# A change to a kernel

A Trainium2 kernel in Tile. Each change is traced through the code before it is run; then its result is given, and at the end why.

## The inputs

From the reference program:

~~~python
kernel_name = 'mk_xattn_seq_d2_seqx_r2_c9be3d'
~~~

The reference program's inputs, by name, type and shape:

~~~text
x: float32 [8, 100, 512]
ctx_1024: float32 [8, 722, 512]
L0_xattn_wq: float32 [512, 512]
L0_xattn_bq: float32 [512]
L0_xattn_wk: float32 [512, 512]
L0_xattn_bk: float32 [512]
L0_xattn_wv: float32 [512, 512]
L0_xattn_bv: float32 [512]
L0_xattn_wo: float32 [512, 512]
L0_xattn_bo: float32 [512]
L0_xattn_ln1_g: float32 [512]
L0_xattn_ln1_b: float32 [512]
L0_xattn_ln2_g: float32 [512]
L0_xattn_ln2_b: float32 [512]
L0_xattn_w1: float32 [512, 2048]
L0_xattn_b1: float32 [2048]
L0_xattn_w2: float32 [2048, 512]
L0_xattn_b2: float32 [512]
L1_xattn_Wq: float32 [512, 1024]
L1_xattn_Wk: float32 [512, 1024]
L1_xattn_Wv: float32 [512, 1024]
L1_xattn_Wfc: float32 [1024, 512]
L1_xattn_gamma: float32 [512]
L1_xattn_beta: float32 [512]
~~~

## The kernel

This version passes the check below. Parts that the changes do not touch are left out, as marked.

~~~python
from contextlib import ExitStack
import concourse.bass as bass
# ... lines 3 to 8 stand in the diff
AF = mybir.ActivationFunctionType
ALU = mybir.AluOpType
AX = mybir.AxisListType
B, SQ, SK, E, FF = 8, 100, 722, 512, 2048
KC = E // 128
HALF = SK // 2
NCH = 6
ROWS = [128, 128, 128, 128, 128, SK - 640]
SQP = 112
TERMS = ((0, 0), (0, 1), (1, 0))
@with_exitstack
def xattn_kernel(
    ctx: ExitStack, tc: tile.TileContext,
    x, cx, wq, bq, wk, bk, wv, bv, wo, bo, g1, b1ln, g2, b2ln, w1, b1, w2, b2,
    Wq, Wk, Wv, Wfc, gamma, beta, out,
):
# ... lines 25 to 45 stand in the diff
        counters[name] = i + 1
# ... lines 47 to 53 stand in the diff
    bqc = cols(bq, KC, "bqc")
    bkc = cols(bk, KC, "bkc")
    bvc = cols(bv, KC, "bvc")
    def psum(shape=(128, 512)):
        return ps_p.tile(list(shape), F32, tag="pp", name="pp")
    def small(n=1, dt=F32, tag="sm"):
        return pool.tile([128, n], dt, tag=f"{tag}{n}", name=f"{tag}{n}", bufs=4)
    def pow2(s, inv, u, k, n):
        t = small(n, I32, "pa")
        nc.vector.tensor_single_scalar(t, u.bitcast(I32), 23, ALU.logical_shift_right)
        t2 = small(n, I32, "pb")
        nc.vector.tensor_scalar(t2, t, 1, None, ALU.add)
        nc.vector.tensor_single_scalar(t, t2, 1, ALU.logical_shift_right)
        nc.vector.tensor_scalar(t2, t, -1, 205 - k, ALU.mult, ALU.add)
        nc.vector.tensor_single_scalar(s.bitcast(I32), t2, 23, ALU.logical_shift_left)
        if inv is not None:
            nc.vector.tensor_scalar(t, t2, -1, 254, ALU.mult, ALU.add)
            nc.vector.tensor_single_scalar(inv.bitcast(I32), t, 23, ALU.logical_shift_left)
    def rsqrt(v, eps, n, p=128, scale=1.0):
        a = small(n, tag="ra")
        nc.vector.tensor_scalar(a[:p], v, eps, None, ALU.add)
        i = small(n, I32, "ri")
        nc.vector.tensor_single_scalar(i[:p], a[:p].bitcast(I32), 1, ALU.logical_shift_right)
        yi = small(n, I32, "ry")
        nc.vector.tensor_scalar(yi[:p], i[:p], -1, 0x5F3759DF, ALU.mult, ALU.add)
        nc.vector.tensor_scalar(a[:p], a[:p], -0.5, None, ALU.mult)
        y = yi.bitcast(F32)
        for it in range(3):
            t = small(n, tag="rt")
            nc.vector.tensor_tensor(t[:p], y[:p], y[:p], ALU.mult)
            nc.vector.tensor_tensor(t[:p], t[:p], a[:p], ALU.mult)
            y2 = small(n, tag="rz")
            nc.vector.scalar_tensor_tensor(y2[:p], t[:p], 1.5, y[:p], ALU.add, ALU.mult)
            y = y2
        if scale != 1.0:
            nc.vector.tensor_scalar(y[:p], y[:p], scale, None, ALU.mult)
        return y
    def colsum(src, n, p=128):
        ps = psum()
        nc.tensor.matmul(out=ps[:, :n], lhsT=ones[:p, :], rhs=src, start=True, stop=True)
        return ps[:, :n]
    def split(hi, lo, src):
# ... lines 96 to 165 stand in the diff
    W1S = dram.tile([FF // 128, 128, KC, 2, 128], F16, name="W1S")
    W2S = dram.tile([FF // 128, 128, 2, E], F16, name="W2S")
    WQS = dram.tile([8, 128, KC, 2, 128], F16, name="WQS")
    WFS = dram.tile([8, 128, 2, E], F16, name="WFS")
    X1 = dram.tile([B, SQ, E], F32, name="X1")
    X2 = dram.tile([B, SQ, E], F32, name="X2")
    def nat():
        return pool.tile([128, E], F32, tag="nat", name="nat", bufs=4)
# ... lines 174 to 182 stand in the diff
        return t
    ucol = const.tile([128, B], F32, name="ucol")
    ctxT = {}
# ... lines 186 to 192 stand in the diff
            for c in range(3 * g, 3 * g + 3):
                n = ROWS[c]
                t = nat()
                nc.sync.dma_start(out=t[:n], in_=cx[b, c * 128 : c * 128 + n, :])
                st = small(6, tag="st")
                nc.vector.bn_stats(st[:n], t[:n])
                nc.vector.bn_aggr(mv[:n, c, :], st[:n])
                ts.append(t)
            rs = rsqrt(mv[:, 3 * g : 3 * g + 3, 1], 1e-5, 3, scale=XS)
# ... lines 202 to 208 stand in the diff
            if g == 1:
                m2 = small(6, tag="m2")
                nc.vector.tensor_tensor(m2, mv[:, :, 0], mv[:, :, 0], ALU.mult)
                nc.vector.tensor_tensor(m2, m2, mv[:, :, 1], ALU.add)
                nc.vector.tensor_reduce(ucol[:, b : b + 1], m2, AX.X, ALU.max)
        return [(2.0, lambda g=g: group(g)) for g in range(2)]
    sc1 = const.tile([128, B], F32, name="sc1")
    isc1 = const.tile([128, B], F32, name="isc1")
    def ctx_scales():
        ps = colsum(ucol, B)
        u = small(B)
        nc.vector.tensor_scalar(u, ps, float(E), None, ALU.mult)
        pow2(sc1, isc1, u, 8, B)
# ... lines 222 to 233 stand in the diff
            m = (n + 15) // 16 * 16
            nc.sync.dma_start_transpose(T[:, :, c * 128 : c * 128 + m], h[:m])
        return [(0.7, lambda c=c: chunk(c)) for c in range(NCH)]
    Vt, KSt, QSt = {}, {}, {}
    def unit_of(u):
        return (0, u, 0) if u < B else (1, (u - B) // 2, (u - B) % 2)
    w1res = {}
    def proj_v(u):
        L, b, hf = unit_of(u)
        def chunk(c):
            if c == 0:
                Vt[u] = pool.tile([128, NCH, 1024], F16, tag="V", name="V")
# ... lines 246 to 261 left out
        L, b, hf = unit_of(u)
        if L == 0:
            q = pool.tile([128, 16, SQ], F16, tag="QS", name="QS")
# ... lines 265 to 269 left out
            q = pool.tile([128, 16, SQ], F16, tag="QS", name="QS").rearrange("p (t h) q -> p t h q", t=2)
# ... lines 271 to 277 left out
    def proj_k(u):
        L, b, hf = unit_of(u)
        kn = {}
        def piece(oc, j):
            w = w0["k"] if L == 0 else w1res["k", hf]
            T = ctxT[L, b]
            if j == 0:
                kn[oc] = pool.tile([128, 2, SK], F16, tag="KN", name="KN", bufs=2)
            K = kn[oc]
            ps = psum()
            sl = slice(j * HALF, (j + 1) * HALF)
            for i, (a, w_) in enumerate(TERMS):
                for kc in range(KC):
                    nc.tensor.matmul(
# ... lines 292 to 298 stand in the diff
                nc.scalar.copy(K[:, 0, sl], ps[:, :HALF])
                nc.vector.tensor_tensor(K[:, 1, sl], ps[:, :HALF], K[:, 0, sl], ALU.subtract)
            if j == 1:
                stack(oc)
        def stack(oc):
            K = kn[oc]
            if L == 0:
                KSt[u, oc] = KS = pool.tile([128, 4, SK], F16, tag="KS", name="KS", bufs=4)
# ... lines 307 to 311 left out
            else:
                if oc % 2 == 0:
                    KSt[u, oc // 2] = pool.tile([128, 4, SK], F16, tag="KS", name="KS", bufs=4)
                KS = KSt[u, oc // 2]
                for j in range(2):
                    for t in range(2):
                        nc.sync.dma_start(
                            out=KS[64 * t : 64 * t + 64, 2 * (oc % 2) + j, :], in_=K[64 * j : 64 * j + 64, t, :])
            if oc == 3:
# ... lines 321 to 327 stand in the diff
        KS, q = KSt[u, h // 4], QSt[u]
        for j in range(2):
            sl = slice(j * HALF, (j + 1) * HALF)
            if L == 0:
                nc.tensor.matmul(out=S[:SQ, j, :HALF], lhsT=q[:, h, :], rhs=KS[:, h % 4, sl], start=True, stop=True)
            else:
                for t in range(2):
                    nc.tensor.matmul(
# ... lines 336 to 347 stand in the diff
        p16 = ring("p16", P16)
        if h % 2 == 0:
            nc.vector.tensor_copy(p16[:SQ, 0, :SK], P)
        else:
# ... lines 352 to 356 left out
    def head_back(u, h, pt):
        L, b, hf = unit_of(u)
# ... lines 359 to 372 left out
        else:
            V = Vt[u].rearrange("p c (h t d) -> p c h t d", t=2, d=64)
# ... lines 375 to 380 left out
        if j == 7:
            finish_o(u, h // 8)
    def finish_o(u, g):
        L, b, hf = unit_of(u)
# ... lines 385 to 397 stand in the diff
    def to_T(src, dst, s=None):
        o = ring("ohl", OHL)
        if s is None:
            split(o[:SQ, :E], o[:SQ, E:], src)
        else:
            nc.vector.tensor_scalar(o[:SQ, :E], src, s, None, ALU.mult)
            nc.vector.scalar_tensor_tensor(o[:SQ, E:], src, s, o[:SQ, :E], ALU.mult, ALU.subtract)
# ... lines 405 to 411 stand in the diff
        n = KC * len(u_list)
        for k in range(n):
            w = wst().rearrange("p (t n) -> p t n", t=2)
            nc.sync.dma_start(out=w, in_=scr[k])
            OT = OTt[u_list[k // KC]]
# ... lines 417 to 422 left out
    invo = const.tile([128, 1], F32, name="invo")
    yT, hT, acc, x2T = {}, {}, {}, {}
    def mean_rs(src, eps, scale=1.0):
        st = small(6, tag="st")
        nc.vector.bn_stats(st[:SQ], src)
        mv = small(2, tag="mv")
        nc.vector.bn_aggr(mv[:SQ], st[:SQ])
        return mv, rsqrt(mv[:SQ, 1:2], eps, 1, SQ, scale)
    def post0(b):
        def fn():
            xb = xs()
            nc.sync.dma_start(out=xb, in_=x[b])
            nc.gpsimd.tensor_tensor(xb, xb, boB, ALU.add)
            ps = project_out([b], WOS)
            x1 = xs()
            nc.vector.scalar_tensor_tensor(x1, ps[:SQ], invo[:SQ], xb, ALU.mult, ALU.add)
# ... lines 439 to 448 stand in the diff
    def ffn(p):
        def norm(j):
            b = 2 * p + j
            acc[b] = a0 = xs()
            nc.sync.dma_start(out=a0, in_=X1[b])
            mv, rs = mean_rs(a0, 1e-5, XS)
# ... lines 455 to 466 stand in the diff
            for i, (a, w_) in enumerate(TERMS):
                for kc in range(KC):
# ... lines 469 to 506 stand in the diff
            ps = psum()
            for i, (a, w_) in enumerate(TERMS):
                for kc in range(KC):
# ... lines 510 to 524 stand in the diff
        def fn():
            xb = xs()
            nc.sync.dma_start(out=xb, in_=X2[b])
            ps = project_out([B + 2 * b, B + 2 * b + 1], WFS)
# ... lines 529 to 531 left out
            nc.vector.scalar_tensor_tensor(y, ps[:SQ], s[:SQ], xb, ALU.mult, ALU.add)
            mv, rs = mean_rs(y, 1e-6)
            nc.vector.tensor_scalar(y, y, mv[:SQ, 0:1], rs[:SQ], ALU.subtract, ALU.mult)
            nc.gpsimd.tensor_tensor(y, y, brow(gamma), ALU.mult)
# ... lines 536 to 687 stand in the diff
                for i, (a, w_) in enumerate(TERMS):
                    for kc in range(KC):
                        nc.tensor.matmul(
# ... lines 691 to 698 stand in the diff
    def merge(lists):
        items = []
        for li, (lo, l) in enumerate(lists):
            tot = sum(c for c, _ in l) or 1.0
            a = 0.0
            for c, f in l:
                items.append((lo + (1.0 - lo) * a / tot, li, lo, c, f))
                a += c
        items.sort(key=lambda t: (t[0], t[1]))
        return [(lo, c, f) for _, _, lo, c, f in items]
# ... lines 709 to 718 stand in the diff
    for u in range(NU):
        if u + 1 < NU:
            fill[u].append(proj_v(u + 1) + proj_k(u + 1))
        if u + 2 < B:
# ... lines 723 to 727 left out
    def after_heads(u, l):
        start[u, len(fill[u])] = 0.4 if u >= B else 0.25
        fill[u].append(l)
    for b in range(B):
        after_heads(b + 1, post0(b))
# ... lines 733 to 755 stand in the diff
        nh = 16 if u < B else 8
        fl = merge([(start.get((u, i), 0.0), f) for i, f in enumerate(fill[u])])
        tot = sum(c for _, c, _ in fl) or 1.0
# ... lines 759 to 779 left out
def kernel(**inputs):
# ... lines 781 to 787 left out
    for name in _INS:
        a = _np.ascontiguousarray(inputs[name])
        arrays[f"in_{name}_dram"] = a
        args.append(nc.dram_tensor(f"in_{name}_dram", a.shape, _mybir.dt.from_np(a.dtype), kind="ExternalInput").ap())
    for i, (shape, dtype) in enumerate(_OUTS):
        dt = _mybir.dt.from_np(_np.dtype(dtype))
        args.append(nc.dram_tensor(f"out_{i}_dram", shape, dt, kind="ExternalOutput").ap())
# ... lines 795 to 799 left out
~~~

## The check

Each version is built for the chip and then run in the instruction-level simulator with its race detector on. The run must end, and the outputs must be finite and agree with the reference within bounds. A version can fail by a data race, a semaphore race, a deadlock, NaN or inf, wrong values, a read of memory that it has not written, or a refusal by the build. The simulator fills memory that was never written with NaN and refuses most reads of bytes that still belong to an earlier tile. Tile gives a tile its slot at its first write; tiles of one tag take their slots in the order in which the code first writes them, while other ready work may be reordered; a deadlock over slots is found when the kernel is built.

## Change 1, to the kernel above

~~~diff
--- before.py
+++ after.py
@@ -3,6 +3,7 @@
 import concourse.tile as tile
 from concourse import mybir
 from concourse._compat import with_exitstack
+from concourse.masks import make_identity
 F32 = mybir.dt.float32
 F16 = mybir.dt.float16
 I32 = mybir.dt.int32
@@ -25,21 +26,30 @@
     nc = tc.nc
     const = ctx.enter_context(tc.tile_pool(name="const", bufs=1))
     pool = ctx.enter_context(tc.tile_pool(name="work", bufs=2))
+    setup = ExitStack()
+    sp = setup.enter_context(tc.tile_pool(name="setup", bufs=1))
     dram = ctx.enter_context(tc.tile_pool(name="scratch", bufs=1, space=bass.MemoryType.DRAM))
     ps_s = ctx.enter_context(tc.tile_pool(name="ps_s", bufs=2, space=bass.MemoryType.PSUM))
-    ps_o = ctx.enter_context(tc.tile_pool(name="ps_o", bufs=2, space=bass.MemoryType.PSUM))
-    ps_p = ctx.enter_context(tc.tile_pool(name="ps_p", bufs=2, space=bass.MemoryType.PSUM))
+    ps_o = ctx.enter_context(tc.tile_pool(name="ps_o", bufs=1, space=bass.MemoryType.PSUM))
+    ps_p = ctx.enter_context(tc.tile_pool(name="ps_p", bufs=3, space=bass.MemoryType.PSUM))
     ones = const.tile([128, 128], F32, name="ones")
     nc.vector.memset(ones, 1.0)
-    def ptile(shape, name, dt=F16):
-        t = const.tile(shape, dt, name=name)
-        nc.gpsimd.memset(t, 0.0)
-        return t
-    hl5 = [ptile([128, 2 * E], f"hl5_{i}") for i in range(2)]
-    mvt = [ptile([128, NCH, 2], f"mv_{i}", F32) for i in range(2)]
-    P16 = [ptile([SQP, 2, 768], f"p16_{i}") for i in range(2)]
-    PT = [ptile([128, 12, 128], f"pt_{i}") for i in range(3)]
-    OHL = [ptile([SQP, 2 * E], f"ohl_{i}") for i in range(2)]
+    ident = const.tile([128, 128], F32, name="ident")
+    make_identity(nc, ident)
+    mvt = [const.tile([128, NCH, 2], F32, name=f"mv_{i}") for i in range(2)]
+    for t in mvt:
+        nc.vector.memset(t, 0.0)
+    P16 = [const.tile([SQP, 2, 768], F16, name=f"p16_{i}") for i in range(2)]
+    PT = [const.tile([128, 12, 128], F16, name=f"pt_{i}") for i in range(3)]
+    OHL = [const.tile([SQP, 2 * E], F16, name=f"ohl_{i}") for i in range(2)]
+    def clear_padding():
+        for t in P16:
+            nc.gpsimd.memset(t[96:SQP], 0.0)
+            nc.gpsimd.memset(t[:, :, SK:768], 0.0)
+        for t in PT:
+            nc.gpsimd.memset(t[:, :, SQP:128], 0.0)
+        for t in OHL:
+            nc.gpsimd.memset(t[96:SQP], 0.0)
     counters = {}
     def ring(name, tiles):
         i = counters.get(name, 0)
@@ -47,7 +57,7 @@
         return tiles[i % len(tiles)]
     def cols(ap, n, name):
         t = const.tile([128, n], F32, name=name)
-        nc.sync.dma_start(out=t, in_=ap.rearrange("(c p) -> p c", p=128))
+        nc.scalar.dma_start(out=t, in_=ap.rearrange("(c p) -> p c", p=128))
         return t
     g1c = cols(g1, KC, "g1c")
     b1lc = cols(b1ln, KC, "b1lc")
@@ -96,70 +106,63 @@
         nc.vector.tensor_copy(hi, src)
         nc.gpsimd.tensor_tensor(lo, src, hi, ALU.subtract)
     XS = 4.0
-    SQS = const.tile([128, 4, 16], F32, name="sqs")
-    wcols = {}
-    def scale_cols(name):
-        t = const.tile([128, 2], F32, name=f"sc_{name}")
-        wcols[name] = t
-        return t
-    def junk():
-        return pool.tile([128, 512], F16, tag="junk", name="junk", bufs=1)
-    def sumsq(dst, raw, scale=1.0):
-        nc.scalar.activation(junk(), raw, AF.Square, scale=scale, accum_out=dst)
-    def bias_cols(dst, raws, bcol, add):
-        n = dst.shape[1]
+    SC = const.tile([128, 2, 17], F32, name="SC")
+    IO, I1, I2, IQ, IK, IV, IF = 0, 1, 5, 9, 11, 13, 15
+    def junk(n=512):
+        return pool.tile([128, n], F16, tag="junk", name="junk", bufs=1)
+    def weighted_rows(raw, c):
+        acc = pool.tile([128, E], F32, tag="nat", name="nat", bufs=4)
+        nc.vector.tensor_scalar(acc, raw[:, 0, :], c[:, 0:1], None, ALU.mult)
+        for kc in range(1, KC):
+            nc.vector.scalar_tensor_tensor(acc, raw[:, kc, :], c[:, kc : kc + 1], acc, ALU.mult, ALU.add)
+        return acc
+    def bias_cols(dst, raw, bcol, add):
+        acc = weighted_rows(raw, bcol)
         ps = psum()
-        for oc in range(n):
-            for kc in range(KC):
-                nc.tensor.matmul(
-                    out=ps[:, oc : oc + 1], lhsT=raws[kc][:, oc * 128 : (oc + 1) * 128],
-                    rhs=bcol[:, kc : kc + 1], start=(kc == 0), stop=(kc == KC - 1))
-        nc.vector.tensor_tensor(dst, ps[:, :n], add, ALU.add)
-    raw0 = {}
-    for name, w, tag, shape in (("k", wk, "V", [128, NCH * 1024]), ("v", wv, "V", [128, NCH * 1024]),
-                                ("q", wq, "ctxT", [128, 8 * 800])):
-        t = pool.tile(shape, F16, tag=tag, name=f"raw_{name}")
-        r = t[:, 0 : 2 * KC * E].bitcast(F32).rearrange("p (c n) -> p c n", c=KC)
-        nc.sync.dma_start(out=r, in_=w.rearrange("(c p) n -> p c n", p=128))
-        raw0[name] = r
-    bias0 = {}
-    u0 = const.tile([128, 3, 2, KC], F32, name="u0")
-    for i, (name, bc) in enumerate((("q", bqc), ("k", bkc), ("v", bvc))):
+        nc.tensor.matmul(out=ps, lhsT=ones, rhs=acc, start=True, stop=True)
+        nc.vector.tensor_tensor(
+            acc.rearrange("p (o n) -> p o n", n=128), ps.rearrange("p (o n) -> p o n", n=128),
+            ident.unsqueeze(1).to_broadcast([128, KC, 128]), ALU.mult)
+        nc.vector.tensor_reduce(dst, acc.rearrange("p (o n) -> p o n", n=128), AX.X, ALU.add)
+        nc.vector.tensor_tensor(dst, dst, add, ALU.add)
+    sig0 = const.tile([128, 1], F32, name="sig0")
+    inv0 = const.tile([128, 3], F32, name="inv0")
+    raw0, bias0, w0, bscaled = {}, {}, {}, {}
+    def load0(name, w):
+        raw0[name] = sp.tile([128, KC, E], F32, tag="raw", name=f"raw_{name}", bufs=2)
+        nc.sync.dma_start(out=raw0[name], in_=w.rearrange("(c p) n -> p c n", p=128))
+    def weight0(i, name, bc):
         r = raw0[name]
+        u = small(8, tag="u0")
         for kc in range(KC):
-            sumsq(u0[:, i, 0, kc : kc + 1], r[:, kc, :], g1c[:, kc : kc + 1])
+            nc.scalar.activation(junk(), r[:, kc, :], AF.Square, scale=g1c[:, kc : kc + 1], accum_out=u[:, kc : kc + 1])
         bb = const.tile([128, KC], F32, name=f"bias_{name}")
-        bias_cols(bb, [r[:, kc, :] for kc in range(KC)], b1lc, bc)
+        bias_cols(bb, r, b1lc, bc)
         bias0[name] = bb
-        nc.vector.tensor_tensor(u0[:, i, 1, :], bb, bb, ALU.mult)
-    ps = colsum(u0.rearrange("p a b c -> p (a b c)"), 24)
-    us = small(6)
-    nc.vector.tensor_reduce(us, ps.rearrange("p (a c) -> p a c", c=KC), AX.X, ALU.add)
-    us3 = us.rearrange("p (a b) -> p a b", b=2)
-    u3 = small(3)
-    nc.vector.tensor_scalar(u3, us3[:, :, 0], float(E), None, ALU.mult)
-    nc.vector.tensor_tensor(u3, u3, us3[:, :, 1], ALU.add)
-    nc.vector.tensor_scalar(u3, u3, 2.0, None, ALU.mult)
-    s0 = const.tile([128, 3], F32, name="s0")
-    inv0 = const.tile([128, 3], F32, name="inv0")
-    pow2(s0, inv0, u3, 0, 3)
-    w0 = {}
-    for i, name in enumerate(("q", "k", "v")):
-        gs = const.tile([128, KC], F32, name=f"gs_{name}")
-        nc.vector.tensor_scalar(gs, g1c, s0[:, i : i + 1], 1.0 / XS, ALU.mult, ALU.mult)
-        w = pool.tile([128, 2, KC, E], F16, tag="wres", name="wres", bufs=4)
+        nc.vector.tensor_tensor(u[:, KC:], bb, bb, ALU.mult)
+        us = small(2, tag="us")
+        nc.vector.tensor_reduce(us, colsum(u, 8).rearrange("p (a c) -> p a c", c=KC), AX.X, ALU.add)
+        ut = small(1, tag="ut")
+        nc.vector.scalar_tensor_tensor(ut, us[:, 0:1], float(E), us[:, 1:2], ALU.mult, ALU.add)
+        nc.vector.tensor_scalar(ut, ut, 2.0, None, ALU.mult)
+        s = small(1, tag="s0")
+        pow2(s, inv0[:, i : i + 1], ut, 0, 1)
+        gs = small(4, tag="gs")
+        nc.vector.tensor_scalar(gs, g1c, s, 1.0 / XS, ALU.mult, ALU.mult)
+        if name == "q":
+            w = sp.tile([128, 2, KC, E], F16, name="wq_hl")
+        else:
+            w = pool.tile([128, 2, KC, E], F16, tag="wres", name="wres", bufs=4)
         for kc in range(KC):
-            nc.scalar.activation(w[:, 0, kc, :], raw0[name][:, kc, :], AF.Copy, scale=gs[:, kc : kc + 1])
-            nc.vector.scalar_tensor_tensor(
-                w[:, 1, kc, :], raw0[name][:, kc, :], gs[:, kc : kc + 1], w[:, 0, kc, :], ALU.mult, ALU.subtract)
+            split_piece(w[:, 0, kc, :], w[:, 1, kc, :], r[:, kc, :], gs[:, kc : kc + 1])
         w0[name] = w
-    bqs = const.tile([128, KC], F32, name="bqs")
-    nc.vector.tensor_scalar(bqs, bias0["q"], s0[:, 0:1], None, ALU.mult)
-    bks = const.tile([128, KC], F32, name="bks")
-    nc.vector.tensor_scalar(bks, bias0["k"], s0[:, 1:2], None, ALU.mult)
-    sig0 = const.tile([128, 1], F32, name="sig0")
-    nc.vector.tensor_tensor(sig0, inv0[:, 0:1], inv0[:, 1:2], ALU.mult)
-    nc.vector.tensor_scalar(sig0, sig0, 32.0 ** -0.5, None, ALU.mult)
+        if name != "v":
+            bs = const.tile([128, KC], F32, name=f"bs_{name}")
+            nc.vector.tensor_scalar(bs, bb, s, None, ALU.mult)
+            bscaled[name] = bs
+    def split_piece(dst_hi, dst_lo, raw, s):
+        nc.scalar.activation(dst_hi, raw, AF.Copy, scale=s)
+        nc.vector.scalar_tensor_tensor(dst_lo, raw, s, dst_hi, ALU.mult, ALU.subtract)
     QD0 = dram.tile([E, 2, B * SQ], F16, name="QD0")
     QD1 = dram.tile([2 * E, 2, B * SQ], F16, name="QD1")
     WOS = dram.tile([KC, 128, 2, E], F16, name="WOS")
@@ -174,9 +177,9 @@
     def hlt():
         return pool.tile([128, 2 * E], F16, tag="hl", name="hl", bufs=2)
     def xs():
-        return pool.tile([SQ, E], F32, tag="xs", name="xs", bufs=4)
+        return more.tile([SQ, E], F32, tag="xs", name="xs", bufs=4)
     def wst():
-        return pool.tile([128, 1024], F16, tag="wst", name="wst", bufs=4)
+        return more.tile([128, 1024], F16, tag="wst", name="wst", bufs=4)
     def brow(row):
         t = xs()
         nc.sync.dma_start(out=t, in_=row.partition_broadcast(SQ))
@@ -186,7 +189,7 @@
     def prep0(b):
         def group(g):
             if g == 0:
-                ctxT[0, b] = pool.tile([128, 8, 800], F16, tag="ctxT", name="ctxT")
+                ctxT[0, b] = pool.tile([128, 8, 736], F16, tag="ctxT", name="ctxT")
             T = ctxT[0, b]
             mv = mvt[b % 2]
             ts = []
@@ -202,7 +205,9 @@
             for j, c in enumerate(range(3 * g, 3 * g + 3)):
                 n, t = ROWS[c], ts[j]
                 nc.vector.tensor_scalar(t[:n], t[:n], mv[:n, c, 0:1], rs[:n, j : j + 1], ALU.subtract, ALU.mult)
-                h = hl5[b % 2] if n < 128 else hlt()
+                h = hlt()
+                if n < 128:
+                    nc.gpsimd.memset(h[64:96], 0.0)
                 split(h[:n, :E], h[:n, E:], t[:n])
                 m = (n + 15) // 16 * 16
                 nc.sync.dma_start_transpose(T[:, :, c * 128 : c * 128 + m], h[:m])
@@ -222,12 +227,14 @@
     def prep1(b):
         def chunk(c):
             if c == 0:
-                ctxT[1, b] = pool.tile([128, 8, 800], F16, tag="ctxT", name="ctxT")
+                ctxT[1, b] = pool.tile([128, 8, 736], F16, tag="ctxT", name="ctxT")
             T = ctxT[1, b]
             n = ROWS[c]
             t = nat()
             nc.sync.dma_start(out=t[:n], in_=cx[b, c * 128 : c * 128 + n, :])
-            h = hl5[b % 2] if n < 128 else hlt()
+            h = hlt()
+            if n < 128:
+                nc.gpsimd.memset(h[64:96], 0.0)
             s = sc1[:n, b : b + 1]
             nc.scalar.activation(h[:n, :E], t[:n], AF.Copy, scale=s)
             nc.vector.scalar_tensor_tensor(h[:n, E:], t[:n], s, h[:n, :E], ALU.mult, ALU.subtract)
@@ -292,7 +299,7 @@
                         out=ps[:, :HALF], lhsT=w[:, w_, kc, oc * 128 : (oc + 1) * 128], rhs=T[:, a * KC + kc, sl],
                         start=(i == 0 and kc == 0), stop=(i == 2 and kc == KC - 1))
             if L == 0:
-                bias = bks[:, oc : oc + 1]
+                bias = bscaled["k"][:, oc : oc + 1]
                 nc.scalar.activation(K[:, 0, sl], ps[:, :HALF], AF.Identity, bias=bias)
                 nc.vector.scalar_tensor_tensor(K[:, 1, sl], ps[:, :HALF], bias, K[:, 0, sl], ALU.add, ALU.subtract)
             else:
@@ -321,7 +328,8 @@
                 load_q(u)
         return [(2.0, lambda oc=oc, j=j: piece(oc, j)) for oc in range(4) for j in range(2)]
     sums, Ot, On = {}, {}, {}
-    sig1 = const.tile([128, B], F32, name="sig1")
+    fo = const.tile([128, 2], F32, name="fo")
+    sig1 = const.tile([128, 2, B], F32, name="sig1")
     def head_front(u, h):
         L, b, hf = unit_of(u)
         S = ps_s.tile([128, 2, 512], F32, tag="S", name="S")
@@ -336,12 +344,12 @@
                         out=S[:SQ, j, :HALF], lhsT=q[:, t, h, :], rhs=KS[:, h % 4, sl], start=(t == 0), stop=(t == 1))
         if h % 8 == 0:
             sums[u, h // 8] = pool.tile([128, 8], F32, tag="sums", name="sums", bufs=3)
-        sg = sig0[:SQ] if L == 0 else sig1[:SQ, b : b + 1]
+        sg = sig0[:SQ] if L == 0 else sig1[:SQ, hf, b : b + 1]
         nm = small(1, tag="nm")
         nc.vector.tensor_reduce(nm[:SQ], S[:SQ, :, :HALF], AX.XY, ALU.max, negate=True)
         nb = small(1, tag="nb")
         nc.vector.tensor_tensor(nb[:SQ], nm[:SQ], sg, ALU.mult)
-        P = pool.tile([SQ, SK], F32, tag="P", name="P", bufs=2)
+        P = more.tile([SQ, SK], F32, tag="P", name="P", bufs=2)
         nc.scalar.activation(
             P.rearrange("p (a k) -> p a k", a=2), S[:SQ, :, :HALF], AF.Exp, bias=nb[:SQ], scale=sg,
             accum_out=sums[u, h // 8][:SQ, h % 8 : h % 8 + 1])
@@ -385,13 +393,14 @@
         rc = small(8, tag="rc")
         nc.vector.reciprocal(rc[:SQ], sums[u, g][:SQ])
         if g == 0:
-            On[u] = pool.tile([SQ, E], F32, tag="On", name="On", bufs=2)
+            On[u] = more.tile([SQ, E], F32, tag="On", name="On", bufs=2)
         if L == 0:
             o = On[u][:, g * 256 : g * 256 + 256].rearrange("p (h d) -> p h d", d=32)
             nc.vector.tensor_reduce(
                 o, Ot[u, g][:SQ].rearrange("p (h t d) -> p h d t", t=2, d=32), AX.X, ALU.add)
             nc.vector.tensor_tensor(o, o, rc[:SQ].unsqueeze(2).to_broadcast([SQ, 8, 32]), ALU.mult)
         else:
+            nc.vector.tensor_scalar(rc[:SQ], rc[:SQ], fo[:SQ, hf : hf + 1], None, ALU.mult)
             nc.vector.tensor_tensor(
                 On[u].rearrange("p (h d) -> p h d", d=64), Ot[u, g][:SQ].rearrange("p (h d) -> p h d", d=64),
                 rc[:SQ].unsqueeze(2).to_broadcast([SQ, 8, 64]), ALU.mult)
@@ -405,7 +414,7 @@
         nc.sync.dma_start_transpose(dst, o)
     OTt = {}
     def o_transposed(u):
-        OTt[u] = pool.tile([128, 8, SQP], F16, tag="OT", name="OT", bufs=3)
+        OTt[u] = more.tile([128, 8, SQP], F16, tag="OT", name="OT", bufs=3)
         to_T(On[u], OTt[u])
     def project_out(u_list, scr):
         ps = psum()
@@ -439,10 +448,10 @@
             nc.sync.dma_start(out=X1[b], in_=x1)
         return [(0.1, lambda: o_transposed(b)), (2.8, fn)]
     b1p = const.tile([128, FF // 128], F32, name="b1p")
-    inv1 = const.tile([128, 1], F32, name="inv1")
-    sh = const.tile([128, 1], F32, name="sh")
+    inv1 = const.tile([128, 4], F32, name="inv1")
+    shb = const.tile([128, 4], F32, name="shb")
+    ish = const.tile([128, 1], F32, name="ish")
     inv2 = const.tile([128, 1], F32, name="inv2")
-    iq1 = const.tile([128, 1], F32, name="iq1")
     invf = const.tile([128, 1], F32, name="invf")
     def pairT(t, i):
         return t[:, i, :].rearrange("p (b q) -> p b q", b=2)[:, :, :SQ]
@@ -455,12 +464,13 @@
             y = xs()
             nc.vector.tensor_scalar(y, a0, mv[:SQ, 0:1], rs[:SQ], ALU.subtract, ALU.mult)
             if j == 0:
-                yT[p] = pool.tile([128, 8, 2 * SQP], F16, tag="yT", name="yT", bufs=1)
+                yT[p] = more.tile([128, 8, 2 * SQP], F16, tag="yT", name="yT", bufs=1)
             to_T(y, yT[p][:, :, j * SQP : (j + 1) * SQP])
             nc.gpsimd.tensor_tensor(a0, a0, brow(b2), ALU.add)
+        hp = {}
         def up(f):
             if f % 8 == 0:
-                hT[p] = pool.tile([128, 8, 2, 2 * SQ], F16, tag="hT", name="hT", bufs=1)
+                hp[0] = more.tile([128, 8, 2 * SQ], F32, tag="big", name="h")
             w = wst().rearrange("p (c t n) -> p c t n", c=KC, t=2)
             nc.sync.dma_start(out=w, in_=W1S[f])
             ps = psum()
@@ -469,38 +479,52 @@
                     nc.tensor.matmul(
                         out=ps[:, : 2 * SQ].rearrange("p (b q) -> p b q", b=2), lhsT=w[:, kc, w_, :],
                         rhs=pairT(yT[p], a * KC + kc), start=(i == 0 and kc == 0), stop=(i == 2 and kc == KC - 1))
-            h = pool.tile([128, 2 * SQ], F32, tag="h", name="h")
-            nc.scalar.activation(h, ps[:, : 2 * SQ], AF.Gelu, bias=b1p[:, f : f + 1], scale=inv1)
-            hi, lo = hT[p][:, f % 8, 0, :], hT[p][:, f % 8, 1, :]
-            nc.vector.tensor_scalar(hi, h, sh, None, ALU.mult)
-            nc.vector.scalar_tensor_tensor(lo, h, sh, hi, ALU.mult, ALU.subtract)
-        def down(k, j):
-            b = 2 * p + j
-            ps = psum()
-            for f in range(8):
-                w = wst().rearrange("p (t n) -> p t n", t=2)
-                nc.sync.dma_start(out=w, in_=W2S[8 * k + f])
+            nc.vector.tensor_scalar(
+                hp[0][:, f % 8, :], ps[:, : 2 * SQ], inv1[:, f // 4 : f // 4 + 1], b1p[:, f : f + 1], ALU.mult, ALU.add)
+        def act(k):
+            h = hp[0]
+            nc.scalar.activation(h, h, AF.Gelu)
+            hT[p] = more.tile([128, 8, 2, 2 * SQ], F16, tag="big", name="hT")
+            for g in range(2):
+                sl = slice(4 * g, 4 * g + 4)
+                s = shb[:, 2 * k + g : 2 * k + g + 1]
+                hi, lo = hT[p][:, sl, 0, :], hT[p][:, sl, 1, :]
+                nc.vector.tensor_scalar(hi, h[:, sl, :], s, None, ALU.mult)
+                nc.vector.scalar_tensor_tensor(lo, h[:, sl, :], s, hi, ALU.mult, ALU.subtract)
+        pd = {}
+        def down(k, f):
+            if f == 0:
+                pd[0], pd[1] = psum(), psum()
+            w = wst().rearrange("p (t n) -> p t n", t=2)
+            nc.sync.dma_start(out=w, in_=W2S[8 * k + f])
+            for j in range(2):
                 for i, (a, w_) in enumerate(TERMS):
                     nc.tensor.matmul(
-                        out=ps[:SQ], lhsT=hT[p][:, f, a, j * SQ : (j + 1) * SQ], rhs=w[:, w_, :],
+                        out=pd[j][:SQ], lhsT=hT[p][:, f, a, j * SQ : (j + 1) * SQ], rhs=w[:, w_, :],
                         start=(f == 0 and i == 0), stop=(f == 7 and i == 2))
-            nc.vector.scalar_tensor_tensor(acc[b], ps[:SQ], inv2[:SQ], acc[b], ALU.mult, ALU.add)
-            if k == 1:
-                x2 = acc[b]
-                nc.sync.dma_start(out=X2[b], in_=x2)
-                sq = small(1, tag="sq")
-                nc.scalar.activation(junk()[:SQ], x2, AF.Square, accum_out=sq[:SQ])
-                u = small(1, tag="u")
-                nc.vector.tensor_copy(u, colsum(sq[:SQ], 1, SQ))
-                s = small(1, tag="sx")
-                inv = small(1, tag="isx")
-                pow2(s, inv, u, 8, 1)
-                sg = sig1[:, b : b + 1]
-                nc.vector.tensor_tensor(sg, inv, iq1, ALU.mult)
-                nc.vector.tensor_scalar(sg, sg, 0.125, None, ALU.mult)
-                if j == 0:
-                    x2T[p] = pool.tile([128, 8, 2 * SQP], F16, tag="yT", name="x2T", bufs=1)
-                to_T(x2, x2T[p][:, :, j * SQP : (j + 1) * SQP], s[:SQ])
+            if f < 7:
+                return
+            for j in range(2):
+                b = 2 * p + j
+                nc.vector.scalar_tensor_tensor(acc[b], pd[j][:SQ], inv2[:SQ], acc[b], ALU.mult, ALU.add)
+                if k == 1:
+                    residual(b, j)
+        def residual(b, j):
+            x2 = acc[b]
+            nc.sync.dma_start(out=X2[b], in_=x2)
+            sq = small(1, tag="sq")
+            nc.scalar.activation(junk()[:SQ], x2, AF.Square, accum_out=sq[:SQ])
+            u = small(1, tag="u")
+            nc.vector.tensor_copy(u, colsum(sq[:SQ], 1, SQ))
+            s = small(1, tag="sx")
+            inv = small(1, tag="isx")
+            pow2(s, inv, u, 8, 1)
+            nc.vector.tensor_tensor(
+                sig1[:, :, b], inv.to_broadcast([128, 2]), SC[:, 1, IQ : IQ + 2], ALU.mult)
+            nc.vector.tensor_scalar(sig1[:, :, b], sig1[:, :, b], 0.125, None, ALU.mult)
+            if j == 0:
+                x2T[p] = more.tile([128, 8, 2 * SQP], F16, tag="yT", name="x2T", bufs=1)
+            to_T(x2, x2T[p][:, :, j * SQP : (j + 1) * SQP], s[:SQ])
         def query(oc):
             w = wst().rearrange("p (c t n) -> p c t n", c=KC, t=2)
             nc.sync.dma_start(out=w, in_=WQS[oc])
@@ -510,15 +534,16 @@
                     nc.tensor.matmul(
                         out=ps[:, : 2 * SQ].rearrange("p (b q) -> p b q", b=2), lhsT=w[:, kc, w_, :],
                         rhs=pairT(x2T[p], a * KC + kc), start=(i == 0 and kc == 0), stop=(i == 2 and kc == KC - 1))
-            qn = pool.tile([128, 2, 400], F16, tag="QN", name="QN")
-            nc.scalar.copy(qn[:, 0, : 2 * SQ], ps[:, : 2 * SQ])
-            nc.vector.tensor_tensor(qn[:, 1, : 2 * SQ], ps[:, : 2 * SQ], qn[:, 0, : 2 * SQ], ALU.subtract)
+            qn = more.tile([128, 2, 2 * SQ], F16, tag="QN", name="QN")
+            nc.scalar.copy(qn[:, 0, :], ps[:, : 2 * SQ])
+            nc.vector.tensor_tensor(qn[:, 1, :], ps[:, : 2 * SQ], qn[:, 0, :], ALU.subtract)
             nc.sync.dma_start(
-                out=QD1[oc * 128 : (oc + 1) * 128, :, 2 * p * SQ : (2 * p + 2) * SQ], in_=qn[:, :, : 2 * SQ])
+                out=QD1[oc * 128 : (oc + 1) * 128, :, 2 * p * SQ : (2 * p + 2) * SQ], in_=qn)
         fs = [(0.5, lambda j=j: norm(j)) for j in range(2)]
         for k in range(2):
             fs += [(1.1, lambda f=f: up(f)) for f in range(8 * k, 8 * k + 8)]
-            fs += [(5.2, lambda k=k, j=j: down(k, j)) for j in range(2)]
+            fs.append((0.1, lambda k=k: act(k)))
+            fs += [(1.3, lambda k=k, f=f: down(k, f)) for f in range(8)]
         qs = [(1.1, lambda oc=oc: query(oc)) for oc in range(8)]
         return fs + qs
     def post1(b):
@@ -536,152 +561,133 @@
             nc.gpsimd.tensor_tensor(y, y, brow(beta), ALU.add)
             nc.sync.dma_start(out=out[b], in_=y)
         return [(5.3, fn)]
-    def raw_piece(w, r, c):
-        t = nat()
-        nc.sync.dma_start(out=t, in_=w[r * 128 : (r + 1) * 128, c * E : (c + 1) * E])
-        return t
-    usq = {}
-    def norm_pieces(name, w, g=None, extra=None):
-        nr, ncb = w.shape[0] // 128, w.shape[1] // E
-        fs = []
-        def col(c, raws):
-            if c == 0 and not raws and name not in usq:
-                usq[name] = const.tile([128, nr * ncb], F32, name=f"usq_{name}")
-        def block(c, rs):
-            if name not in usq:
-                usq[name] = const.tile([128, nr * ncb], F32, name=f"usq_{name}")
-            raws = []
-            for r in rs:
-                t = raw_piece(w, r, c)
-                sumsq(usq[name][:, c * nr + r : c * nr + r + 1], t, 1.0 if g is None else g[:, r : r + 1])
-                raws.append(t)
-            if extra is not None:
-                extra(c, raws)
-        for c in range(ncb):
-            for r in range(0, nr, 4):
-                fs.append((0.8, lambda c=c, r=r: block(c, range(r, r + 4))))
-        return fs
-    def total(name):
-        n = usq[name].shape[1]
-        ps = colsum(usq[name], n)
-        u = small(1, tag="ut")
-        nc.vector.tensor_reduce(u, ps, AX.X, ALU.add)
-        return u
-    def split_piece(dst_hi, dst_lo, raw, s):
-        nc.scalar.activation(dst_hi, raw, AF.Copy, scale=s)
-        nc.vector.scalar_tensor_tensor(dst_lo, raw, s, dst_hi, ALU.mult, ALU.subtract)
-    def split_stream(w, scol, store, order):
-        def one(r, c):
-            t = raw_piece(w, r, c)
-            h = hlt()
-            split_piece(h[:, :E], h[:, E:], t, scol(r))
-            store(r, c, h)
-        return [(0.5, lambda r=r, c=c: one(r, c)) for r, c in order]
-    def rows_store(scr):
-        return lambda r, c, h: nc.sync.dma_start(out=scr[r], in_=h.rearrange("p (t n) -> p t n", t=2))
-    def cols_store(scr):
-        def f(r, c, h):
-            hv = h.rearrange("p (t f n) -> p t f n", t=2, n=128)
-            for t in range(2):
-                nc.sync.dma_start(out=scr[4 * c : 4 * c + 4, :, r, t, :].rearrange("f p n -> p f n"), in_=hv[:, t])
-        return f
+    usum = const.tile([128, 4], F32, name="usum")
+    def block(w, r, c, col, g=None, extra=None, scales=None, store=None, dst=None):
+        raw = more.tile([128, KC, E], F32, tag="big", name="raw")
+        nc.sync.dma_start(
+            out=raw, in_=w[r * E : (r + 1) * E, c * E : (c + 1) * E].rearrange("(c p) n -> p c n", p=128))
+        u = small(4, tag="ub")
+        for kc in range(KC):
+            nc.scalar.activation(
+                junk(), raw[:, kc, :], AF.Square, scale=1.0 if g is None else g[:, kc : kc + 1],
+                accum_out=u[:, kc : kc + 1])
+        ut = small(1, tag="ut")
+        nc.vector.tensor_reduce(ut, colsum(u, KC), AX.X, ALU.add)
+        pow2(SC[:, 0, col : col + 1], SC[:, 1, col : col + 1], ut, 7, 1)
+        if extra is not None:
+            extra(raw, ut)
+        if scales is not None:
+            scales()
+        s = SC[:, 0, col : col + 1]
+        if g is None:
+            sc = [s] * KC
+        else:
+            gs = small(4, tag="gs")
+            nc.vector.tensor_scalar(gs, g, s, None, ALU.mult)
+            sc = [gs[:, kc : kc + 1] for kc in range(KC)]
+        if dst is not None:
+            for kc in range(KC):
+                split_piece(dst[:, 0, kc, :], dst[:, 1, kc, :], raw[:, kc, :], sc[kc])
+            return
+        o = more.tile([128, 4, 1024], F16, tag="big", name="whl")
+        if store[1] == "rows":
+            v = o.rearrange("p c (t n) -> p c t n", t=2)
+            for kc in range(KC):
+                split_piece(v[:, kc, 0, :], v[:, kc, 1, :], raw[:, kc, :], sc[kc])
+        else:
+            v = o.rearrange("p f (c t n) -> p f c t n", c=KC, t=2)
+            for kc in range(KC):
+                split_piece(v[:, :, kc, 0, :], v[:, :, kc, 1, :], raw[:, kc, :].rearrange("p (f n) -> p f n", n=128), sc[kc])
+        scr, _, at = store
+        nc.sync.dma_start(
+            out=scr[at : at + 4].rearrange("f p a b -> p f (a b)") if store[1] == "rows"
+            else scr[at : at + 4].rearrange("f p a b c -> p f (a b c)"), in_=o)
     def jobs_wo():
-        boR = {}
-        def extra(c, raws):
+        def extra(raw, ut):
+            a = weighted_rows(raw, bias0["v"])
             ps = psum()
-            for kc in range(KC):
-                bb = pool.tile([128, SQ], F32, tag="bb", name="bb", bufs=1)
-                nc.vector.tensor_copy(bb, bias0["v"][:, kc : kc + 1].to_broadcast([128, SQ]))
-                nc.tensor.matmul(out=ps[:SQ], lhsT=bb, rhs=raws[kc], start=(kc == 0), stop=(kc == KC - 1))
+            nc.tensor.matmul(out=ps[:SQ], lhsT=ones[:, :SQ], rhs=a, start=True, stop=True)
             nc.vector.tensor_tensor(boB, ps[:SQ], brow(bo), ALU.add)
-        so = scale_cols("o")
         def scales():
-            pow2(so[:, 0:1], so[:, 1:2], total("o"), 7, 1)
-            nc.vector.tensor_tensor(invo, so[:, 1:2], inv0[:, 2:3], ALU.mult)
-        return (norm_pieces("o", wo, extra=extra) + [(0.3, scales)]
-                + split_stream(wo, lambda r: so[:, 0:1], rows_store(WOS), [(r, 0) for r in range(4)]))
+            nc.vector.tensor_tensor(invo, SC[:, 1, IO : IO + 1], inv0[:, 2:3], ALU.mult)
+        return [(JC, lambda: block(wo, 0, 0, IO, extra=extra, scales=scales, store=(WOS, "rows", 0)))]
+    JC = 4.0
     def jobs_w1():
         g2c = cols(g2, KC, "g2c")
         b2lc = cols(b2ln, KC, "b2lc")
         b1c = cols(b1, FF // 128, "b1c")
-        def extra(c, raws):
-            bias_cols(b1p[:, 4 * c : 4 * c + 4], raws, b2lc, b1c[:, 4 * c : 4 * c + 4])
-        s1 = scale_cols("1")
-        gs = const.tile([128, KC], F32, name="gs_1")
+        def one(c):
+            def extra(raw, ut):
+                nc.vector.tensor_copy(usum[:, c : c + 1], ut)
+                bias_cols(b1p[:, 4 * c : 4 * c + 4], raw, b2lc, b1c[:, 4 * c : 4 * c + 4])
+            block(w1, 0, c, I1 + c, g=g2c, extra=extra, store=(W1S, "cols", 4 * c))
         def scales():
-            u = total("1")
-            pow2(s1[:, 0:1], s1[:, 1:2], u, 7, 1)
-            nc.vector.tensor_scalar(inv1, s1[:, 1:2], 1.0 / XS, None, ALU.mult)
-            nc.vector.tensor_scalar(gs, g2c, s1[:, 0:1], None, ALU.mult)
+            nc.vector.tensor_scalar(inv1, SC[:, 1, I1 : I1 + 4], 1.0 / XS, None, ALU.mult)
             bb = small(16, tag="bsq")
             nc.vector.tensor_tensor(bb, b1p, b1p, ALU.mult)
-            ub = small(1, tag="ub")
+            ub = small(1, tag="u")
             nc.vector.tensor_reduce(ub, colsum(bb, 16), AX.X, ALU.add)
+            u = small(1, tag="ut")
+            nc.vector.tensor_reduce(u, usum, AX.X, ALU.add)
             uh = small(1, tag="uh")
             nc.vector.scalar_tensor_tensor(uh, u, float(E), ub, ALU.mult, ALU.add)
             nc.vector.tensor_scalar(uh, uh, 2.0, None, ALU.mult)
-            sht = scale_cols("h")
-            pow2(sht[:, 0:1], sht[:, 1:2], uh, 0, 1)
-            nc.vector.tensor_copy(sh, sht[:, 0:1])
-        return (norm_pieces("1", w1, g=g2c, extra=extra) + [(0.3, scales)]
-                + split_stream(w1, lambda r: gs[:, r : r + 1], cols_store(W1S),
-                               [(r, c) for c in range(4) for r in range(4)]))
+            pow2(shb[:, 0:1], ish, uh, 0, 1)
+        return [(JC, lambda c=c: one(c)) for c in range(4)] + [(0.3, scales)]
     def jobs_w2():
-        s2 = scale_cols("2")
         def scales():
-            pow2(s2[:, 0:1], s2[:, 1:2], total("2"), 7, 1)
-            nc.vector.tensor_tensor(inv2, s2[:, 1:2], wcols["h"][:, 1:2], ALU.mult)
-        return (norm_pieces("2", w2) + [(0.3, scales)]
-                + split_stream(w2, lambda r: s2[:, 0:1], rows_store(W2S), [(r, 0) for r in range(16)]))
+            m = small(1, tag="sx")
+            nc.vector.tensor_reduce(m, SC[:, 0, I2 : I2 + 4], AX.X, ALU.min)
+            nc.vector.tensor_tensor(m, m, shb[:, 0:1], ALU.mult)
+            nc.vector.tensor_scalar(shb, SC[:, 1, I2 : I2 + 4], m, None, ALU.mult)
+            nc.vector.tensor_reduce(m, SC[:, 1, I2 : I2 + 4], AX.X, ALU.max)
+            nc.vector.tensor_tensor(inv2, m, ish, ALU.mult)
+        return [(JC, lambda r=r: block(w2, r, 0, I2 + r, store=(W2S, "rows", 4 * r))) for r in range(4)] + [(0.3, scales)]
     def jobs_wq1():
-        s = scale_cols("q1")
+        return [(JC, lambda c=c: block(Wq, 0, c, IQ + c, store=(WQS, "cols", 4 * c))) for c in range(2)]
+    def jobs_wfc():
         def scales():
-            pow2(s[:, 0:1], s[:, 1:2], total("q1"), 7, 1)
-            nc.vector.tensor_copy(iq1, s[:, 1:2])
-        return (norm_pieces("q1", Wq) + [(0.3, scales)]
-                + split_stream(Wq, lambda r: s[:, 0:1], cols_store(WQS), [(r, c) for c in range(2) for r in range(4)]))
-    def jobs_wfc():
-        s = scale_cols("f")
-        def scales():
-            pow2(s[:, 0:1], s[:, 1:2], total("f"), 7, 1)
-            nc.vector.tensor_tensor(invf, s[:, 1:2], wcols["v1"][:, 1:2], ALU.mult)
-        return (norm_pieces("f", Wfc) + [(0.3, scales)]
-                + split_stream(Wfc, lambda r: s[:, 0:1], rows_store(WFS), [(r, 0) for r in range(8)]))
-    def jobs_kv_norm():
-        def scales():
-            for n in ("k1", "v1"):
-                s = scale_cols(n)
-                pow2(s[:, 0:1], s[:, 1:2], total(n), 7, 1)
-        return norm_pieces("k1", Wk) + norm_pieces("v1", Wv) + [(0.3, scales)]
-    def jobs_kv_split(hf):
-        def one(n, w, kc):
-            if kc == 0:
-                w1res[n, hf] = pool.tile([128, 2, KC, E], F16, tag="wres", name="wres", bufs=4)
-            t = raw_piece(w, kc, hf)
-            split_piece(w1res[n, hf][:, 0, kc, :], w1res[n, hf][:, 1, kc, :], t, wcols[n + "1"][:, 0:1])
-        return [(0.5, lambda n=n, w=w, kc=kc: one(n, w, kc)) for n, w in (("v", Wv), ("k", Wk)) for kc in range(KC)]
+            s, i = small(2, tag="sf"), small(2, tag="if")
+            m = small(1, tag="sx")
+            nc.vector.tensor_tensor(s, SC[:, 0, IV : IV + 2], SC[:, 0, IF : IF + 2], ALU.mult)
+            nc.vector.tensor_tensor(i, SC[:, 1, IV : IV + 2], SC[:, 1, IF : IF + 2], ALU.mult)
+            nc.vector.tensor_reduce(m, s, AX.X, ALU.min)
+            nc.vector.tensor_scalar(fo, i, m, None, ALU.mult)
+            nc.vector.tensor_reduce(invf, i, AX.X, ALU.max)
+        return [(JC, lambda r=r: block(Wfc, r, 0, IF + r, store=(WFS, "rows", 4 * r))) for r in range(2)] + [(0.3, scales)]
+    def jobs_kv(hf):
+        def one(n, w, col):
+            w1res[n, hf] = pool.tile([128, 2, KC, E], F16, tag="wres", name="wres", bufs=4)
+            block(w, 0, hf, col + hf, dst=w1res[n, hf])
+        return [(JC, lambda n=n, w=w, c=c: one(n, w, c)) for n, w, c in (("v", Wv, IV), ("k", Wk, IK))]
     def sig1_finish(b):
         def fn():
-            sg = sig1[:, b : b + 1]
-            nc.vector.tensor_tensor(sg, sg, isc1[:, b : b + 1], ALU.mult)
-            nc.vector.tensor_tensor(sg, sg, wcols["k1"][:, 1:2], ALU.mult)
+            sg = sig1[:, :, b]
+            nc.vector.tensor_scalar(sg, sg, isc1[:, b : b + 1], None, ALU.mult)
+            nc.vector.tensor_tensor(sg, sg, SC[:, 1, IK : IK + 2], ALU.mult)
         return [(0.1, fn)]
-    def queries0():
-        xT = pool.tile([128, 8, 800], F16, tag="ctxT", name="xqT")
+    xT = sp.tile([128, 8, 800], F16, name="xqT")
+    def queries0_in():
         xf = x.rearrange("b q e -> (b q) e")
+        xn = sp.tile([128, 7, E], F32, name="xn")
+        nc.sync.dma_start(out=xn[:, :6, :], in_=xf[:768].rearrange("(r p) e -> p r e", p=128))
+        nc.sync.dma_start(out=xn[:32, 6, :], in_=xf[768:])
+        mv = sp.tile([128, 7, 2], F32, name="xmv")
+        nc.vector.memset(mv, 0.0)
         for r in range(7):
             n = 128 if r < 6 else 32
-            t = nat()
-            nc.sync.dma_start(out=t[:n], in_=xf[r * 128 : r * 128 + n, :])
             st = small(6, tag="st")
-            nc.vector.bn_stats(st[:n], t[:n])
-            mv = small(2, tag="mv")
-            nc.vector.bn_aggr(mv[:n], st[:n])
-            rs = rsqrt(mv[:n, 1:2], 1e-5, 1, n, XS)
-            nc.vector.tensor_scalar(t[:n], t[:n], mv[:n, 0:1], rs[:n], ALU.subtract, ALU.mult)
+            nc.vector.bn_stats(st[:n], xn[:n, r, :])
+            nc.vector.bn_aggr(mv[:n, r, :], st[:n])
+        rs = rsqrt(mv[:, :, 1], 1e-5, 7, 128, XS)
+        for r in range(7):
+            n = 128 if r < 6 else 32
+            t = xn[:n, r, :]
+            nc.vector.tensor_scalar(t, t, mv[:n, r, 0:1], rs[:n, r : r + 1], ALU.subtract, ALU.mult)
             h = hlt()
-            split(h[:n, :E], h[:n, E:], t[:n])
+            split(h[:n, :E], h[:n, E:], t)
             nc.sync.dma_start_transpose(xT[:, :, r * 128 : r * 128 + n], h[:n])
+    def queries0_mm():
         for j in range(2):
             for oc in range(KC):
                 ps = psum()
@@ -691,8 +697,8 @@
                             out=ps[:, :400], lhsT=w0["q"][:, w_, kc, oc * 128 : (oc + 1) * 128],
                             rhs=xT[:, a * KC + kc, j * 400 : (j + 1) * 400],
                             start=(i == 0 and kc == 0), stop=(i == 2 and kc == KC - 1))
-                bias = bqs[:, oc : oc + 1]
-                qn = pool.tile([128, 2, 400], F16, tag="QN", name="QN")
+                bias = bscaled["q"][:, oc : oc + 1]
+                qn = sp.tile([128, 2, 400], F16, tag="QN0", name="QN0", bufs=1)
                 nc.scalar.activation(qn[:, 0], ps[:, :400], AF.Identity, bias=bias)
                 nc.vector.scalar_tensor_tensor(qn[:, 1], ps[:, :400], bias, qn[:, 0], ALU.add, ALU.subtract)
                 nc.sync.dma_start(out=QD0[oc * 128 : (oc + 1) * 128, :, j * 400 : (j + 1) * 400], in_=qn)
@@ -709,10 +715,26 @@
     def run(l):
         for _, f in l:
             f()
-    queries0()
-    run(prep0(0))
+    load0("v", wv)
+    p0 = prep0(0)
+    run(p0[:1])
+    load0("k", wk)
+    weight0(2, "v", bvc)
+    run(p0[1:])
+    load0("q", wq)
+    weight0(1, "k", bkc)
+    queries0_in()
+    weight0(0, "q", bqc)
+    nc.vector.tensor_tensor(sig0, inv0[:, 0:1], inv0[:, 1:2], ALU.mult)
+    nc.vector.tensor_scalar(sig0, sig0, 32.0 ** -0.5, None, ALU.mult)
+    clear_padding()
     run(proj_v(0))
-    run(proj_k(0))
+    k0 = proj_k(0)
+    run(k0[:-1])
+    queries0_mm()
+    run(k0[-1:])
+    setup.close()
+    more = ctx.enter_context(tc.tile_pool(name="more", bufs=2, reuse_waits="tile"))
     run(prep0(1))
     NU = 3 * B
     fill = {u: [] for u in range(NU)}
@@ -733,23 +755,23 @@
         after_heads(B + 2 * b + 1, [(0.1, lambda b=b: o_transposed(B + 2 * b))])
         if b < B - 1:
             after_heads(B + 2 * b + 2, [(0.1, lambda b=b: o_transposed(B + 2 * b + 1))] + post1(b))
-    fill[0].append(jobs_wo() + jobs_w1())
-    j2 = jobs_w2()
-    fill[1].append(j2[:12])
-    fill[2].append(j2[12:])
-    fill[2].append(jobs_wq1())
-    fill[4].append(jobs_kv_norm())
-    fill[5].append(jobs_kv_split(0))
-    fill[6].append(jobs_wfc())
-    fill[7].append(jobs_kv_split(1))
+    side = {u: [] for u in range(NU)}
+    side[0] += jobs_wo() + jobs_w1()
+    side[1] += jobs_w2()
+    side[2] += jobs_wq1() + jobs_kv(0)
+    side[7] += jobs_kv(1) + jobs_wfc()
+    for b in range(4):
+        side[7] += sig1_finish(b)
     for p, (a, e) in enumerate(((3, 5), (5, 7), (7, 9), (9, 12))):
         fs = ffn(p)
         k = e - a
         cut = [len(fs) * i // k for i in range(k + 1)]
         for i in range(k):
-            fill[a + i].append(fs[cut[i] : cut[i + 1]])
-    for b in range(B):
-        fill[7 if b < 4 else 12].append(sig1_finish(b))
+            side[a + i] += fs[cut[i] : cut[i + 1]]
+    for u in range(NU):
+        fill[u].append(side[u])
+    for b in range(4, B):
+        fill[12].append(sig1_finish(b))
     LAG = 2
     pending = []
     for u in range(NU):
~~~

### Trace

1. Hunks in order.
   - Pools: SBUF pool `setup`, closed later and followed by `more`. `ps_o` goes to 1 buffer, `ps_p` to 3.
   - `ident` is added. Full memsets of `P16`, `PT` and `OHL` become `clear_padding`. `hl5` goes.
   - `cols` moves to the scalar queue.
   - Layer-0 weights use `load0`/`weight0`, with `bias_cols` through `weighted_rows`. `SC` has 17 columns.
   - `xs`, `wst`, `P`, `On`, `OT`, `yT` and `QN` move to `more`. `ctxT` shrinks to 736 columns.
   - `sig1` is [128,2,B]. `fo`, `shb`, `ish` and a 4-column `inv1` are new.
   - FFN: tag `big` holds `h` and `hT`, and `down` keeps two PSUM tiles across items.
   - `block` replaces norm plus split for each weight. `queries0` is split in two.
   - The main sequence and the `side` lists are new.

2. PSUM. `S` is [128,2,512] F32, two banks times 2 = 4. `ps_o` takes 1 bank and `ps_p` 3, total 8. `Ot` for one group is 8 heads times 64 = 512 columns. `finish_o` runs at `j == 7`, before the next group's first matmul, so one `Ot` slot serializes without a cycle in code order.

3. Does `pd[0], pd[1] = psum(), psum()` starve tag `pp`? Both are first written in `down(k,0)` and read after `down(k,7)`, with projection pieces from other lists between. One of three slots remains. `piece`, `query`, `colsum` and `bias_cols` each hold one tile and consume it in the same item. A strict rotation would hand a later tile the slot of `pd[0]`, but slots come from a free pool. `acc[b]` is likewise held in `xs` over many later allocations. The two `start=True` flags touch separate banks; the Trainium skill's PSUM page limits the clear to the bank written. No cycle appears.

4. Padding. For `P16`, `t[96:SQP]` zeroes rows 96..111 and `t[:, :, SK:768]` zeroes columns 722..767. Later writes cover rows 0..99; the printed copy covers `[:SQ, 0, :SK]`, while the write of half 1 is left out. `PT` columns 112..127 are zeroed, the rest coming from transposes of 112 rows. `OHL` rows 96..111 are zeroed and `to_T` writes rows 0..99 in both halves. `clear_padding()` precedes every head. Starts 0 and 96 are quadrant starts.

5. Last context chunk: n = 722 − 640 = 82, m = 96. `nc.gpsimd.memset(h[64:96], 0.0)` precedes the writes of rows 0..81, so rows 82..95 are zero. The transpose writes columns 640..735, exactly the new 736. K reads at most 722. The V reads are in omitted lines, but the old version wrote context only to 736 as well.

6. `bias_cols`: `acc[p,n]` sums `raw[p,kc,n]*b[kc*128+p]`. The ones matmul puts the column sum on every partition, and `ident` picks n = p inside each 128 block, so `dst[p,o]` is bias o*128+p. There is one PSUM input. `acc` is overwritten after the matmul reads it, a tracked dependency. In `weight0`, four `accum_out` columns and four squared biases fill all 8 columns before `colsum(u, 8)`.

7. Setup order. `raw` has 2 slots: v, k, then q reuses v's slot after `weight0(2, "v", bvc)`. `queries0_in` fills `xn` rows 0..127 for r < 6 and 0..31 for r = 6 (768 + 32 = 800). `mv` is zeroed first, so `rsqrt` on all 128 rows is finite. `queries0_mm()` comes before `run(k0[-1:])`, the piece that calls `load_q(0)`, so QD0 is written before it is read. No `more` user runs before `more` exists.

8. Tag `big`, 2 slots. In a block, `raw` then `whl`. In FFN, k = 0: `h` filled by `up(0..7)`, `hT` in `act`; k = 1: `h` takes the old `h` slot, `hT` waits for the down matmuls of k = 0. `side[u]` is one sequential list; in unit 7 `jobs_kv(1)` and `jobs_wfc` stand before `ffn(2)`. Thus no third live tile is needed. `yT` with one slot alternates `yT`, `x2T` after the last readers.

9. Scales. W1 block c covers f = 4c..4c+3, matching `inv1[:, f // 4]`. For W2, `shb[r] = m/s2[r]` with m = sh·min(s2), so each product carries m, and `inv2` = max(1/s2)·`ish` = 1/m. `act` uses column 2k+g, equal to f//4 for the group. For V/Wfc, `fo` = m/(sv·sf) and `invf` = 1/m. Query block oc//4 and K half hf pair with `sig1[:, hf, b]`. `jobs_wq1` in unit 2 precedes `residual`, first in units 3..4.

10. Is `sig1_finish` early? For b = 0..3 it follows `jobs_kv(1)` in unit 7, and FFN 0 and 1 ended in units 4 and 6. For b = 4..7 it runs in unit 12, after FFN 3 (units 9..11) and before unit 16. `isc1` is produced by `ctx_scales`, whose call is left out; the old finishing list began at the start of unit 7, so the new read is not earlier.

11. `wres` has 4 slots: w0 v, w0 k, layer-1 half 0 in unit 2, then half 1 in unit 7. The last w0 readers are `proj_v(7)` and `proj_k(7)` in unit 6. Half 1 is first needed by unit 9's projection in unit 8. Good.

12. DRAM layouts. `o` is [128,4,1024]. "rows" stores row block 4r+kc as (t n); "cols" stores block 4c+f as (c t n), the same forms that `wst` views read. Shapes match for WOS, W1S, W2S, WQS and WFS.

13. SBUF in bytes per partition. `pool`: nat 8192, hl 4096, ctxT 23552, V 24576, QS 6400, KN 5824, KS 23168, wres 32768, junk 1024: 129600. Large constants: `ones`, `ident` 1024, `mvt` 128, P16+PT+OHL 19456, `boB` about 2048: 22656. `setup`: raw 16384, wq_hl 8192, xqT 12800, xn 14336, xmv 64, QN0 1600: 53376. `more`: xs 8192, wst 8192, P 5824, On 4096, OT 5376, yT 3584, big 16384, QN 1600: 53248. With the larger, 205632. About 44 small-tag units of 4×32 give 5632 and small constants about 1150, total near 212420. The Trainium skill's SBUF page gives about 208 KiB, 212992. It fits by some 0.5 KiB, with a few omitted tags uncertain.

14. Reuse of `setup` bytes by `more`: `reuse_waits="tile"` names waits on former tiles; the builder's exact action is not printed. Nothing printed leaves an unordered access.

15. Weighing: no definite fault was found. The riskiest new access is the pair `pd[0]`, `pd[1]` held over interleaved items, closed by every other item holding one `pp` tile with three buffers. Next are the narrow SBUF total and the reuse of `setup` memory. A pass is expected; a space refusal is the leading alternative.

Verdict before the run: it passes the check (chance of passing: 80 in 100).

### Result

The version passed the check.

## Why change 1 passed

A near version deadlocked:

~~~text
DeadlockException: Deadlock detected!
Tile whl_7286 (needed by I-7287, InstActivation from kernel.py::164) is waiting for a slot of tag 'big' of pool 'more' (bufs=2); all of that tag's slots are held by h_7080, raw_7262.
Tile wst_7598 (needed by I-7599, InstDMACopy from kernel.py::424) is waiting for a slot of tag 'wst' (without tag= or offset=, a tile's tag is its name) of pool 'more' (bufs=4); all of that tag's slots are held by wst_7528, wst_7583, wst_7588, wst_7593.
[cut]
~~~

From that version to this one:

~~~diff
--- before.py
+++ after.py
@@ -756,9 +756,11 @@
         if b < B - 1:
             after_heads(B + 2 * b + 2, [(0.1, lambda b=b: o_transposed(B + 2 * b + 1))] + post1(b))
-    fill[0].append(jobs_wo() + jobs_w1())
-    fill[1].append(jobs_w2())
-    fill[2].append(jobs_wq1() + jobs_kv(0))
-    fill[6].append(jobs_wfc())
-    fill[7].append(jobs_kv(1))
+    side = {u: [] for u in range(NU)}
+    side[0] += jobs_wo() + jobs_w1()
+    side[1] += jobs_w2()
+    side[2] += jobs_wq1() + jobs_kv(0)
+    side[7] += jobs_kv(1) + jobs_wfc()
+    for b in range(4):
+        side[7] += sig1_finish(b)
     for p, (a, e) in enumerate(((3, 5), (5, 7), (7, 9), (9, 12))):
         fs = ffn(p)
@@ -766,7 +768,9 @@
         cut = [len(fs) * i // k for i in range(k + 1)]
         for i in range(k):
-            fill[a + i].append(fs[cut[i] : cut[i + 1]])
-    for b in range(B):
-        fill[7 if b < 4 else 12].append(sig1_finish(b))
+            side[a + i] += fs[cut[i] : cut[i + 1]]
+    for u in range(NU):
+        fill[u].append(side[u])
+    for b in range(4, B):
+        fill[12].append(sig1_finish(b))
     LAG = 2
     pending = []
~~~

The fragile place is tag `big` of pool `more`, two slots shared by `raw`, `whl`, `h` and `hT`. A storing `block` needs two at once, because `raw` is still read while `whl` is filled. `ffn` returns 2 + 17 + 17 + 8 = 44 items. For a two-unit span the cut falls at 22, after `up(8)`, `up(9)` and `up(10)`, so the second `h` stays live across the unit boundary.

In the near version, `fill[6].append(jobs_wfc())` was a separate list merged with the second half of `ffn(1)`. The message shows the result: `whl_7286` waits while `h_7080` and `raw_7262` hold both slots. In that version the Wfc blocks are the only storing blocks in a unit that also holds FFN items, so the pair is a Wfc block and that FFN's `h`. `jobs_kv` uses `dst` and needs no `whl`. The queued `act` item that would free `h` also first writes `hT`, another tile of tag `big`, and it lies behind the block in code order.

Here `side[7] += jobs_kv(1) + jobs_wfc()` stands before `side[a + i] += fs[cut[i] : cut[i + 1]]`, and `side[6]` holds only the second half of `ffn(1)`. `fill[u].append(side[u])` gives `merge` one ordered list, so no storing block falls between `h` and its last reader. The rule, first writes of a tag in code order with finite slots, comes from the check's text and the message.

On a chip. No chip run of this version is shown, and a pass in the simulator leaves that open.

The trace in hindsight. Step 8 decided it: one sequential `side` list, with `jobs_kv(1)` and `jobs_wfc` before `ffn(2)`. It did not say that `h` crosses the cut at item 22, nor that unit 6 must hold no storing block ahead of the last reader of `h`; step 15 ranked `pd` as riskier than `big`.

Step 13 recounts to 129600 + 22656 + 53376 = 205632, but its small-tag total was an estimate. The build settles that the space fits. The pass also settles, for the checker, the `reuse_waits="tile"` doubt of step 14 and the `pp` holding of step 3. Steps 2, 4, 5 and 10 leaned partly on left-out lines, and step 3's free pool was assumed.

To carry over. When work lists that share a slot tag are interleaved, count the tiles live at every merge and cut point, including one held across a unit boundary, against `bufs`. A block needing two slots must not land between another tile's first write and last read when only two exist and that last read comes with a later first write of the same tag.
